# A change to a kernel

A Trainium2 kernel in Tile. Each change is traced through the code before it is run; then its result is given, and at the end why.

## The inputs

The reference program's inputs, by name, type and shape:

~~~text
L0_attn_a_x: float32 [4, 512, 128]
L0_attn_a_W: float32 [400, 128]
L0_attn_b_Wi: float32 [128, 128]
L0_attn_b_Wf: float32 [128, 128]
L0_attn_b_Wg: float32 [128, 128]
L0_attn_b_conv_i: float32 [128, 4]
L0_attn_b_conv_f: float32 [128, 4]
L0_attn_b_g_norm_weight: float32 [128]
L0_attn_b_Wo: float32 [128, 128]
L0_ffn_gate_w: float32 [8, 128]
L0_ffn_expert_bias: float32 [8]
L0_ffn_w1: float32 [8, 128, 352]
L0_ffn_w2: float32 [8, 352, 128]
L0_ffn_w3: float32 [8, 128, 352]
~~~

## The kernel

This version passes the check below. Parts that the changes do not touch are left out, as marked.

~~~python
from contextlib import ExitStack
import concourse.bass as bass
import concourse.tile as tile
from concourse import mybir
from concourse.masks import make_identity
from concourse._compat import with_exitstack
FP = mybir.dt.float32
BF = mybir.dt.bfloat16
I32 = mybir.dt.int32
AF = mybir.ActivationFunctionType
ALU = mybir.AluOpType
AX = mybir.AxisListType
PSUM = bass.MemoryType.PSUM
P = 128
LN_EPS = 1e-5
ATT_EPS = 1e-7
RMS_EPS = 1e-5
NEG = -1.0e30
LOW = -3.0e38
ET = mybir.EngineType
BIAS = {"PE": 0.0, "DVE": 0.3, "ACT": 0.0, "POOL": 0.0, "SP": 0.0}
class Val:
    def __init__(self, kind, tile=None):
        self.kind, self.t = kind, tile
        self.users, self.end, self.slot = 0, 0.0, None
        self.parts = {}
class Op:
    def __init__(self, engs, fn, vals, pri, late, size, table):
        self.engs, self.fn, self.vals, self.pri, self.late = engs, fn, vals, pri, late
        self.size, self.table = size, table
        self.preds, self.succs, self.waits = set(), [], 0
        self.ready, self.fin, self.eng = 0.0, 0.0, None
class Plan:
    HOP = 0.2
    LULL, PART, FILL = 0.6, 0.7, 0.22
    def __init__(self, slots, pairs):
        self.free = {k: [[0.0, t] for t in ts] for k, ts in slots.items()}
        self.pairs = [[0.0, 0.0, t] for t in pairs]
        self.ops = []
        self.table = "ln"
        self.sent = 0
        self.log, self.fills = [], []
    def op(self, engs, fn, r=(), w=(), pri=0.0, late=None, after=(), hold=(), size=0.0,
           table=None):
        vals = list(hold)
        for v in hold:
            v.users += 1
        o = Op(dict(engs), fn, vals, pri, late, size, table)
        o.preds.update(after)
        for how, items in ((0, r), (1, w)):
            for it in items:
                v, part = it if isinstance(it, tuple) else (it, None)
                if v not in vals:
                    vals.append(v)
                    v.users += 1
                hit = v.parts if part is None else [p for p in (part, None) if p in v.parts]
                for p in hit:
                    o.preds.update(v.parts[p][0])
                    if how:
                        o.preds.update(v.parts[p][1])
        for how, items in ((0, r), (1, w)):
            for it in items:
                v, part = it if isinstance(it, tuple) else (it, None)
                if how:
                    if part is None:
                        v.parts = {}
                    v.parts[part] = ([o], [])
                else:
                    if part is None and v.parts:
                        for p in v.parts:
                            v.parts[p][1].append(o)
                    else:
                        v.parts.setdefault(part, ([], []))[1].append(o)
        o.preds.discard(o)
        self.ops.append(o)
        return o
    def room(self, v):
# ... lines 78 to 82 left out
        elif v.kind == "b2":
            got = [
                (max(p[0], p[1]), False, i, 0)
                for i, p in enumerate(self.pairs) if p[0] is not None and p[1] is not None
            ]
        else:
            got = [(s[0], False, i, 0) for i, s in enumerate(self.free[v.kind]) if s[0] is not None]
        return got
    def pick(self, v, t):
        got = self.room(v)
        return min((max(a, t), sib, a, i, h) for a, sib, i, h in got)
    def take(self, v, t):
        at, _, _, i, h = self.pick(v, t)
        if v.kind == "b1":
            v.t = self.pairs[i][2][:, h, :]
            self.pairs[i][h] = None
        elif v.kind == "b2":
            v.t = self.pairs[i][2]
            self.pairs[i][0] = self.pairs[i][1] = None
        else:
            v.t = self.free[v.kind][i][1]
            self.free[v.kind][i][0] = None
        v.slot = (i, h)
    def give(self, v):
        i, h = v.slot
        if v.kind == "b1":
            self.pairs[i][h] = v.end
        elif v.kind == "b2":
            self.pairs[i][0] = self.pairs[i][1] = v.end
        else:
            self.free[v.kind][i][0] = v.end
    def run(self):
# ... lines 115 to 118 left out
        ready = sorted((o for o in self.ops if not o.waits), key=lambda o: o.pri)
        clock = {"PE": 0.0, "DVE": 2.1, "ACT": 3.6, "POOL": 0.0, "SP": 0.0}
        left = len(self.ops)
        moved = 0.0
        while left:
            best = self.choose(ready, clock, True) or self.choose(ready, clock, False)
            assert best, [(o.pri, [v.kind for v in o.vals if v.kind and v.slot is None]) for o in ready]
            start, o, e = best
            ready.remove(o)
            if e == "PE":
                self.lull(clock[e], start)
            for v in o.vals:
# ... lines 131 to 138 left out
            if o.late is not None and e in ("SP", "ACT"):
                moved = max(moved, clock[e]) + o.size
                o.fin = moved + o.late
            o.fn({"PE": self.nc.tensor, "DVE": self.nc.vector, "ACT": self.nc.scalar,
                  "POOL": self.nc.gpsimd, "SP": self.nc.sync}[e])
            if e == "POOL":
                self.sent = max(0, self.sent - 1)
            self.log.append((start, clock[e], e, o))
# ... lines 147 to 160 left out
    def lull(self, t0, t1):
        n = int(((t1 - t0) * self.PART - 0.1) / self.FILL)
        free = [(p[h], i, h) for i, p in enumerate(self.pairs) for h in range(2)
                if p[h] is not None and p[h] <= t0 + 0.1]
        if t1 - t0 < self.LULL or n < 1 or t0 < 2.5 or not free:
            return
        _, i, h = min(free)
        for _ in range(n):
            self.nc.tensor.matmul(self.pairs[i][2][:, h, 0 : self.idle.shape[1]], self.idle, self.idle,
                                  start=True, stop=True)
        self.pairs[i][h] = t0 + n * self.FILL
        self.fills.append((t0, t1, n))
    def choose(self, ready, clock, keep):
# ... lines 174 to 176 left out
        for o in ready:
            at = o.ready
            need = [v for v in o.vals if v.kind and v.slot is None]
            ok = True
            if need:
# ... lines 182 to 184 left out
                for v in need:
                    if not self.room(v):
                        ok = False
                n2 = [v for v in need if v.kind == "b2"]
                if ok and len(n2) > 1 and len(self.room(n2[0])) < len(n2):
                    ok = False
                if not ok:
                    if keep and at <= now + 2.0:
                        kept |= groups
                    continue
                if len(n2) > 1:
                    at = max(at, sorted(a for a, _, _, _ in self.room(n2[0]))[len(n2) - 1])
                for v in need:
                    at = max(at, self.pick(v, at)[0])
            e = min(o.engs, key=lambda e: max(clock[e], at) + o.engs[e] + BIAS[e])
            cand[e].append((max(clock[e], at), o))
        best = None
        for e, cs in cand.items():
# ... lines 203 to 232 left out
):
    nc = tc.nc
    B, T, C = x.shape
    NB = T // P
    NH = W.shape[0] - 3 * C
    HS = C // NH
    HV = HS + 1
    NG = NH // 4
    NE, _, HID = w1.shape
    CK = conv_i.shape[1]
    PAD = CK - 1
    FCH = [(f, min(P, HID - f)) for f in range(0, HID, P)]
    NF_ = len(FCH)
    HD = NF_ * P
    assert C == P
    HT = B // 2 * NB
    ALL = (2 * HT * P + NE * (P - 1)) // P
    NS = min(most, ALL)
    tagn = "all" if over is None else ""
    GR = 4
    RW = C + 1
    NROW = 2 * HT * P
    FIRST, PER = 12, 1
    assert T == 4 * P and C == P and HS == 8 and NH == 16
    const = ctx.enter_context(tc.tile_pool(name="const", bufs=1))
    psum = ctx.enter_context(tc.tile_pool(name="psum", bufs=1, space=PSUM))
    def tile_of(shape, nm, dt=FP):
        return const.tile(shape, dt, tag=nm, name=nm)
    def many(nm, n, shape, dt=FP):
        return [tile_of(shape, f"{nm}{k}", dt) for k in range(n)]
    banks = psum.tile([P, 8, T], FP, tag="ps", name="ps")
    pairs_ps = [banks[:, 2 * k : 2 * k + 2, :] for k in range(4)]
    vt = many("v", 2, [P, NB, NH // 2, 3, HV])
    ot = many("vo", 2, [P, 6, NH // 2, 3, HV])
    gst = [tile_of([P, 2, 4, T], f"gst{k}", BF) for k in range(2)]
    padt = many("pd", 4, [P, PAD + T])
    xkt = many("xk", 4, [P, NB, RW])
    wst = many("ws", 6, [P, HID + HD])
    plan = Plan(
        {
            "k2": many("k2_", 16, [P, T]),
            "k4": many("k4_", 6, [P, 2 * T]),
            "dec": many("dec", 3, [P, 2 * T]),
            "v": vt, "vo": ot, "gs": gst, "pad": padt,
            "ws": wst,
            "ab": many("ab", 3, [P, P]),
            "lq": many("lq", 2, [P, 2, NB * NH]),
            "rest": many("rest", 2, [P, NB * NH]),
            "G3": many("G3_", 2, [P, 3, NB * NH], BF),
            "GT": many("GT_", 2, [NB * NH, 3, P], BF),
            "st": many("st", 6, [P, NB, 10]),
            "yb": many("yb", 3, [P, 2, NB * 4 * 2 * HV]),
# ... lines 285 to 291 left out
            "h2": many("h2_", 6, [P, 2, NB * NE]),
            "hot": many("hot", 2, [P, NB + 1, NE], BF),
        },
        pairs_ps,
    )
    plan.nc = nc
    op = plan.op
    def fixed(shape, nm, dt=FP):
        return Val(None, tile_of(shape, nm, dt))
    def new(kind):
        return Val(kind)
    def ve(n, ps=False):
        return 0.12 + n * (0.00098 if ps else 0.0009)
    def act(n):
        return 0.215 + n * 0.00071
    def pool(n):
        return 0.3 + n * 0.0019
    def either(n):
        return {"DVE": ve(n, True), "ACT": act(n)}
    def flex(n):
        return {"DVE": ve(n) + 0.1, "POOL": pool(n)}
    def pe(n, passes=2):
        return passes * (0.03 + n * 0.0008)
    def pb(n):
        return 0.03 + n * 0.0006
    def copy(e, dst, src):
        if e is nc.scalar:
            e.copy(dst, src)
        else:
            e.tensor_copy(dst, src)
    def fours(t):
        return t.rearrange("p (n c) -> p n c", n=NB)
    xs = [fixed([P, NB, C], f"x{b}") for b in range(B)]
    wnat = new("k2")
    wT = fixed([P, 4, P], "wT")
    wfk = fixed([P, CK, C], "wfk")
    gnat = fixed([NE, C], "gnat")
    gT = fixed([P, NE], "gT")
    bias8 = fixed([P, NE], "bias8")
    we = fixed([P, NF_, NE, C], "we")
    hw = fixed([P, 4, C], "hw")
    cw = fixed([P, 2, CK], "cw")
    gn = fixed([P, 1], "gn")
    gn2 = fixed([P, 1], "gn2")
    zero = fixed([P, RW], "zero")
    ident, ones, upto, after_, negm = (
        fixed([P, P], nm) for nm in ("ident", "ones", "upto", "after", "negm")
    )
    negm4 = fixed([P, 4, P], "negm4", BF)
    identb, upto_b, ones_b = (fixed([P, P], nm, BF) for nm in ("identb", "upto_b", "ones_b"))
    mhalf, aeps = fixed([P, 1], "mhalf"), fixed([P, 1], "aeps")
    kidx, jidx, eidx = fixed([P, NB], "kidx"), fixed([P, NS], "jidx"), fixed([P, NE], "eidx")
    hsel = fixed([P, NG], "hsel")
    slots_v = [Val(None, t) for t in vt + ot + gst + padt + xkt]
    slots_w = [Val(None, t) for t in wst]
    xg = [Val(None, tc.dram_tile([ALL * P, RW], FP, name=f"xg{tagn}{k}")) for k in range(4)]
    yg = [Val(None, tc.dram_tile([NROW, C], FP, name=f"yg{tagn}{k}")) for k in range(4)]
    plan.idle = ones.t
    def sp(fn, r=(), w=(), pri=0.0, late=2.2, after=(), cost=0.5, size=0.1, q="SP"):
        return op({q: cost}, fn, r, w, pri, late, after, size=size)
    PRE, LATER, INIT = -5000.0, -4000.0, -2500.0
    sp(lambda e: e.dma_start(out=xs[0].t, in_=x[0].rearrange("(n p) c -> p n c", p=P)),
       w=[xs[0]], pri=PRE, size=1.3)
    sp(lambda e: (
        e.dma_start(out=fours(wnat.t)[:, 0:3, :], in_=W[0 : 3 * C, :].rearrange("(k p) c -> p k c", p=P)),
        e.dma_start(out=fours(wnat.t)[:NH, 3, :], in_=W[3 * C : 3 * C + NH, :]),
    ), w=[wnat], pri=PRE + 1, cost=1.0, size=1.0)
    for b in range(1, B):
        sp(lambda e, b=b: e.dma_start(out=xs[b].t, in_=x[b].rearrange("(n p) c -> p n c", p=P)),
           w=[xs[b]], pri=PRE + 2 + b, size=1.3)
    def pl(fn, r=(), w=(), pri=PRE, n=128):
        return op({"POOL": pool(n)}, fn, r, w, pri)
    pl(lambda e: make_identity(nc, ident.t), w=[ident], n=300)
    pl(lambda e: e.affine_select(
        out=upto.t, in_=ones.t, pattern=[[1, P]], compare_op=ALU.is_ge, fill=0.0,
        base=0, channel_multiplier=-1), r=[ones], w=[upto], pri=PRE + 2)
    pl(lambda e: e.affine_select(
        out=after_.t, in_=ones.t, pattern=[[-1, P]], compare_op=ALU.is_gt, fill=0.0,
        base=0, channel_multiplier=1), r=[ones], w=[after_], pri=PRE + 3)
    op({"DVE": 0.2}, lambda e: e.memset(mhalf.t, -0.5), w=[mhalf], pri=PRE - 1)
    op({"DVE": 0.2}, lambda e: e.memset(aeps.t, ATT_EPS), w=[aeps], pri=PRE + 1)
    op({"DVE": ve(P)}, lambda e: e.tensor_scalar(negm.t, upto.t, -NEG, NEG, ALU.mult, ALU.add),
       r=[upto], w=[negm], pri=INIT)
    op({"DVE": ve(T)}, lambda e: e.tensor_copy(
        negm4.t, negm.t.unsqueeze(1).to_broadcast([P, 4, P])), r=[negm], w=[negm4], pri=INIT)
    op({"DVE": ve(P)}, lambda e: e.tensor_copy(identb.t, ident.t), r=[ident], w=[identb], pri=INIT)
    op({"DVE": ve(P)}, lambda e: e.tensor_reduce(
        hsel.t, ident.t.rearrange("p (j g d) -> p g j d", g=NG, d=HS), AX.XY, ALU.add),
       r=[ident], w=[hsel], pri=INIT)
    for k, t in enumerate(padt):
        pl(lambda e, t=t: e.memset(t[:, 0:PAD], 0.0), w=[slots_v[6 + k]], n=32, pri=-600.0)
    for k, t in enumerate(xkt):
        pl(lambda e, t=t, k=k: e.iota(
            t[:, :, C : C + 1].rearrange("p n o -> p (n o)").bitcast(I32), pattern=[[P, NB]],
            base=k % 2 * HT * P + k // 2 * T, channel_multiplier=1), w=[slots_v[10 + k]], n=32, pri=-600.0)
    pl(lambda e: (
        e.memset(zero.t[:, 0:C], 0.0),
        e.iota(zero.t[:, C : C + 1].bitcast(I32), pattern=[[0, 1]], base=NROW,
               channel_multiplier=0),
    ), w=[zero], n=128, pri=LATER + 1)
    for k, t in enumerate(wst):
        pl(lambda e, t=t: e.memset(t[:, 2 * HID :], 0.0), w=[slots_w[k]], n=32, pri=-600.0)
    pl(lambda e: e.memset(ones_b.t, 1.0), w=[ones_b], n=64, pri=-600.0)
    op({"DVE": ve(P)}, lambda e: e.tensor_tensor(upto_b.t, upto.t, ident.t, ALU.subtract),
       r=[upto, ident], w=[upto_b], pri=-600.0)
    pl(lambda e: e.iota(kidx.t, pattern=[[P, NB]], base=0, channel_multiplier=0,
                        allow_small_or_imprecise_dtypes=True), w=[kidx], n=32, pri=-600.0)
    pl(lambda e: e.iota(jidx.t, pattern=[[1, NS]], base=0, channel_multiplier=0,
                        allow_small_or_imprecise_dtypes=True), w=[jidx], n=32, pri=-600.0)
    pl(lambda e: e.iota(eidx.t, pattern=[[1, NE]], base=-NE, channel_multiplier=0,
                        allow_small_or_imprecise_dtypes=True), w=[eidx], n=32, pri=-600.0)
    def initial(mark):
        for k, t in enumerate(vt):
            op({"POOL": 1.2}, lambda e, t=t: (
                e.memset(t, 0.0), e.memset(t[:, :, :, 0::2, HS:HV], 1.0)),
               w=[slots_v[k]], pri=INIT + 20 * k, after=mark)
        for k, t in enumerate(ot):
            op({"POOL": 1.3}, lambda e, t=t: e.memset(t, 0.0), w=[slots_v[2 + k]],
               pri=INIT + 1 + 20 * k, after=mark)
        for k, t in enumerate(gst):
            for u in range(2):
                op({"DVE": 1.76}, lambda e, t=t, u=u: e.memset(t[:, u], 1.0 - 2.0 * u),
                   w=[(slots_v[4 + k], u)], pri=INIT + 2 + u + 20 * k, after=mark)
    warm = new("b1")
    for k in range(14):
        op({"PE": 0.45}, lambda e: e.matmul(
            warm.t[:, 0:P], ones.t, ones.t, start=True, stop=True), r=[ones], w=[warm], pri=INIT)
    pw = new("b1")
    op({"PE": 0.8}, lambda e: [
        e.transpose(fours(pw.t)[:, k, :], fours(wnat.t)[:, k, :], ident.t) for k in range(3)
    ] + [e.transpose(fours(pw.t)[:, 3, :NH], fours(wnat.t)[:NH, 3, :], ident.t[:NH, :NH])],
       r=[wnat, ident], w=[pw], pri=PRE)
    op({"ACT": act(400)}, lambda e: (
        e.copy(wT.t[:, 0:3, :], fours(pw.t)[:, 0:3, :]), e.copy(wT.t[:, 3, :NH], fours(pw.t)[:, 3, :NH])
    ), r=[pw], w=[wT], pri=PRE)
    def later(mark):
        a = [mark]
        sp(lambda e: (
            e.dma_start(out=gnat.t, in_=gate_w),
            e.dma_start(out=bias8.t, in_=expert_bias.partition_broadcast(P)),
        ), w=[gnat, bias8], pri=LATER, after=a, cost=1.0)
        sp(lambda e: (
            e.dma_start(out=cw.t[:, 0, :], in_=conv_i), e.dma_start(out=cw.t[:, 1, :], in_=conv_f),
            e.dma_start(out=gn.t, in_=g_norm.unsqueeze(1)),
        ), w=[cw, gn], pri=LATER + 1, after=a, cost=1.5)
        for k, w in enumerate((Wi, Wf, Wg, Wo)):
            sp(lambda e, k=k, w=w: e.dma_start(out=hw.t[:, k, :], in_=w), w=[(hw, k)],
               pri=LATER + 2 + k, after=a, size=0.4)
        big = []
        def piece(fn, r, w, size, pri):
            big.append(sp(fn, r=r, w=w, pri=pri, size=size, after=a + big[-1:]))
        def cleared(k):
            n = (NS + 2) // 3
            for c in range(0, NS, n):
                m = min(n, NS - c)
                piece(lambda e, c=c, m=m, k=k: e.dma_start(
                    out=xg[k].t[c * P : (c + m) * P].rearrange("(n p) c -> p n c", p=P),
                    in_=zero.t.unsqueeze(1).to_broadcast([P, m, RW])),
                    [zero], [(xg[k], c)], 2.5, LATER + 10 + k)
        cleared(0)
        for x_ in range(0, NE, 2):
            for k, (f0, fn) in enumerate(FCH):
                piece(lambda e, k=k, f0=f0, fn=fn, x_=x_: e.dma_start(
                    out=we.t[:fn, k, x_ : x_ + 2, :],
                    in_=w2[x_ : x_ + 2, f0 : f0 + fn, :].rearrange("e f c -> f e c")),
                    [], [(we, (k, x_))], 1.0, LATER + 11)
        for k in range(1, 4):
            cleared(k)
        pw2 = new("b1")
        op({"PE": 0.2}, lambda e: e.transpose(pw2.t[:, 0:NE], gnat.t, ident.t[:NE, :NE]),
           r=[gnat, ident], w=[pw2], pri=LATER)
        op({"DVE": 0.2}, lambda e: e.tensor_copy(gT.t, pw2.t[:, 0:NE]), r=[pw2], w=[gT], pri=LATER)
        op({"DVE": 0.2}, lambda e: e.tensor_scalar(gn2.t, gn.t, -0.5, None, ALU.mult),
           r=[gn], w=[gn2], pri=LATER)
        dg = new("k2")
        op({"POOL": pool(T)}, lambda e: e.tensor_tensor(
            dg.t.rearrange("p (k c) -> p k c", k=CK),
            ident.t.unsqueeze(1).to_broadcast([P, CK, C]),
            cw.t[:, 1, :].unsqueeze(2).to_broadcast([P, CK, C]), ALU.mult),
           r=[ident, cw], w=[dg], pri=-600.0)
        pc = new("b1")
        op({"PE": pe(T)}, lambda e: e.matmul(pc.t, ones.t, dg.t, start=True, stop=True),
           r=[ones, dg], w=[pc], pri=-600.0)
        op({"DVE": ve(T, True)}, lambda e: e.tensor_tensor(
            wfk.t, pc.t.rearrange("p (k c) -> p k c", k=CK),
            hw.t[:, 1, :].unsqueeze(1).to_broadcast([P, CK, C]), ALU.mult),
           r=[pc, hw], w=[wfk], pri=-600.0)
    def normed(b, dst, part, pri, start=()):
        st = new("st")
        xb = xs[b]
        for n in range(NB):
            op({"DVE": 0.21}, lambda e, n=n: e.bn_stats(st.t[:, n, 0:6], xb.t[:, n, :]),
               r=[xb], w=[(st, n)], pri=pri, after=start)
        op({"DVE": 0.3}, lambda e: [e.bn_aggr(st.t[:, n, 6:8], st.t[:, n, 0:6]) for n in range(NB)],
           r=[st], w=[st], pri=pri)
        op({"POOL": 1.4}, lambda e: (
            e.tensor_scalar(st.t[:, :, 8], st.t[:, :, 7], LN_EPS, None, ALU.add),
            e.tensor_tensor(st.t[:, :, 9], st.t[:, :, 8], mhalf.t[:, 0:1].to_broadcast([P, NB]), ALU.pow),
        ), r=[st, mhalf], w=[st], pri=pri)
        op({"DVE": 0.2}, lambda e: e.scalar_tensor_tensor(
# ... lines 492 to 500 left out
        return last
    def turned(src, part, dst, at, pri):
        ps = new("b1")
        op({"PE": 0.46}, lambda e: [
            e.transpose(ps.t[:, n * P : (n + 1) * P],
                        src.t[:, part * T + n * P : part * T + (n + 1) * P], ident.t)
            for n in range(NB)
        ], r=[(src, part * NB + n) for n in range(NB)] + [ident], w=[ps], pri=pri, hold=[dst])
        op(either(T), lambda e: copy(e, dst.t[:, at : at + T], ps.t), r=[ps], w=[(dst, part)], pri=pri)
    pairs = [(i, j) for j in range(NB - 1) for i in range(j + 1, NB)]
    NF = NB - 1
# ... lines 512 to 515 left out
    def gates(b, pri):
# ... lines 517 to 524 left out
        qT, kf, lq, v = new("k2"), new("k2"), new("lq"), new("v")
        op({"PE": 2 * pe(T)}, lambda e: [
            e.matmul(pp.t[:, w, :], wT.t[:, w, :], xnT.t, start=True, stop=True) for w in range(2)
        ], r=[wT, xnT], w=[pp], pri=pri, hold=[qT, kf])
        pr = new("b2")
        wg = wT.t.rearrange("p k c -> p (k c)")[:, 2 * P : 3 * P + NH]
        p4 = lambda: pr.t.rearrange("p k (u c) -> p (k u) c", u=2)
        op({"PE": 1.05}, lambda e: [
            e.matmul(p4()[:, n, 0 : P + NH], xnT.t[:, n * P : (n + 1) * P], wg, start=True, stop=True)
            for n in range(NB)
# ... lines 535 to 544 left out
        lns.append(op({"ACT": 0.6}, lambda e: (
            e.activation(lq.t[:, 1, :], lq.t[:, 1, :], AF.Exp),
            e.activation(lq.t[:, 1, :], lq.t[:, 1, :], AF.Ln, bias=ones.t[:, 0:1]),
        ), r=[lq, ones], w=[lq], pri=pri))
        for n in range(NB):
            op(either(P), lambda e, n=n: copy(
                e, v.t[:, n, :, 0::2, 0:HS],
                p4()[:, n, 0:P].rearrange("p (m e d) -> p m e d", e=2, d=HS)),
               r=[pr] + slots_v[0:2], w=[(v, n)], pri=pri)
        op({"DVE": 0.2}, lambda e: e.tensor_tensor(
            lq.t[:, 0, :], lq.t[:, 0, :], lq.t[:, 1, :], ALU.subtract), r=[lq], w=[lq], pri=pri)
        pg = new("b1")
        G3, rest, ab = new("G3"), new("rest"), new("ab")
        op({"PE": 0.9}, lambda e: (
            e.matmul(pg.t[:, 0:n0], upto.t, lq.t[:, 0, :], start=True, stop=True),
            e.matmul(pg.t[:, n0 : n0 + n1], after_.t, lq.t[:, 0, 0:n1], start=True, stop=True),
            e.matmul(pg.t[:, n0 + n1 : n0 + n1 + n2], ones.t, lq.t[:, 0, NH : NH + n2],
                     start=True, stop=True),
        ), r=[upto, after_, ones, lq], w=[pg], pri=pri, hold=[G3, rest, ab])
        gv = lambda t: t.rearrange("p (g j n) -> p g j n", g=NG, n=NB)
        ge = lambda: pg.t[:, 0:n0].rearrange("p (n j g) -> p g j n", n=NB, g=NG)
        op({"DVE": 0.85}, lambda e: (
            e.tensor_copy(gv(G3.t[:, 0, :]), ge()),
# ... lines 568 to 574 left out
        p3v = lambda: p3.t[0 : NB * NH, 0 : 3 * P].rearrange("p (r t) -> p r t", r=3)
        op({"PE": 0.35}, lambda e: [
            e.matmul(p3v()[:, k, :], G3.t[:, k, :], identb.t, start=True, stop=True) for k in range(3)
        ], r=[G3, identb], w=[p3], pri=pri, hold=[GT])
        op(either(3 * P), lambda e: copy(e, GT.t, p3v()), r=[p3], w=[GT], pri=pri)
        gd = Val(None, tc.dram_tile([NB * NH, 3, P], BF, name=f"gd{tagn}{b}"))
        sp(lambda e: e.dma_start(out=gd.t, in_=GT.t), r=[GT], w=[gd], pri=pri)
        gs = new("gs")
        mark = None
        for n in range(NB):
            rows = lambda n=n: gd.t.rearrange("(h n) r t -> n r h t", n=NB)[n]
            for u in range(2):
                r0 = 32 * n + 3 * u
                mark = sp(lambda e, r0=r0, u=u, rows=rows: e.dma_start(
                    out=gs.t[r0 : r0 + 3, u].rearrange("p g (j t) -> p (g j) t", t=P), in_=rows()),
                   r=[gd, (slots_v[4], u), (slots_v[5], u)], w=[(gs, (n, u))], pri=pri + 0.1 * n)
        o = new("vo")
        a4 = lambda: ab.t.rearrange("p (k m e) -> p k m e", m=NH // 2, e=2)
        for k, (i, j) in enumerate(pairs):
            near = i == j + 1
            by = NF + j if near else 2 * NF + i - 2
            op({"POOL": 0.5, "DVE": 0.3}, lambda e, k=k, j=j, near=near, by=by: e.tensor_tensor(
                o.t[:, k, :, 0::2, :],
                v.t[:, j, :, 0::2, :] if near else o.t[:, k - 1, :, 0::2, :],
                a4()[:, by, :, :].unsqueeze(3).to_broadcast([P, NH // 2, 2, HV]), ALU.mult),
               r=[ab] + ([(v, j)] if near else [(o, k - 1)]) + slots_v[2:4], w=[(o, k)], pri=pri + 0.2)
        made[b] = (qT, kf, v, o, ab, gs)
        return mark
    ROUND = (((0, 0, 4),), ((1, 1, 3), (3, 3, 1)), ((2, 2, 2),))
    AT = {(t, 0): (0, t * P) for t in range(NB)}
    AT.update({(1, 1): (1, 0), (2, 1): (1, P), (3, 1): (1, 2 * P), (3, 3): (1, 3 * P)})
    AT.update({(2, 2): (2, 0), (3, 2): (2, P)})
    accs = {}
    def attend(b, g, pri):
        qT, kf, v, o, ab, gs = made[b]
        m, ev = g // 2, g % 2
        n_ = 4 * b + g
        start = [done[n_ - 2]] if n_ > 1 else []
        kT = new("k2")
        op({"POOL": 1.56, "DVE": 0.42}, lambda e: e.tensor_scalar(
            kT.t, kf.t, hsel.t[:, g : g + 1], None, ALU.mult), r=[kf, hsel], w=[kT], pri=pri - 1.0, after=start)
        dec = [new("dec") for _ in range(2)]
        def decay(half):
            pd = new("b2")
            def go(e):
                for k in range(2):
                    e.matmul(pd.t[:, k, :], identb.t, negm4.t, start=True, stop=False)
                for hh in range(4):
                    for k in range(2):
                        r, t = 32 * (2 * half + k), slice(hh * P, (hh + 1) * P)
                        e.matmul(pd.t[:, k, t], gs.t[r : r + 6, 0, g, t], gs.t[r : r + 6, 1, g, t],
                                 start=False, stop=(hh == 3))
            op({"PE": 1.0}, go, r=[identb, negm4] + [(gs, (2 * half + k, u)) for k in range(2) for u in range(2)],
               w=[pd], pri=pri - 0.4, after=start, hold=[dec[half]])
            exps.append(op({"ACT": act(2 * T)}, lambda e: e.activation(
                dec[half].t, pd.t.rearrange("p k t -> p (k t)"), AF.Exp),
               r=[pd], w=[dec[half]], pri=pri - 1.4, table=("ln", "exp")))
        tiles = {}
        def scores(rnd, pri):
            n = sum(tn for _, _, tn in ROUND[rnd]) * P
            sps = [new("b2") for _ in range(2)]
            pas = [new("k4" if n == T else "k2") for _ in range(2)]
            def go(e):
                c = 0
                for s, t0, tn in ROUND[rnd]:
                    for hh in range(4):
                        r = slice(32 * hh, 32 * hh + 32)
                        e.matmul(sps[hh // 2].t[:, hh % 2, c : c + tn * P],
                                 kT.t[r, s * P : (s + 1) * P], qT.t[r, t0 * P : (t0 + tn) * P],
                                 start=True, stop=True)
                    c += tn * P
            op({"PE": 0.9 * n / T + 0.05}, go, r=[kT, qT], w=sps, pri=pri, after=start, hold=pas)
            for pr in range(2):
                pa = pas[pr]
                view = lambda pa=pa: pa.t.rearrange("p (u c) -> p u c", u=2)
                tiles[rnd, pr] = (pa, view)
                op({"DVE": ve(2 * n, True) + 0.02, "ACT": act(2 * n) - 0.05}, lambda e, pr=pr, view=view: (
                    e.activation(view(), sps[pr].t[:, :, 0:n], AF.Abs)
                    if e is nc.scalar else e.tensor_scalar(
                        view().bitcast(I32), sps[pr].t[:, :, 0:n].bitcast(I32), 0x7FFFFFFF, None,
                        ALU.bitwise_and)
                ), r=[sps[pr]], w=[pa], pri=pri + 0.05)
                op({"ACT": act(2 * n)}, lambda e, pa=pa: e.activation(
                    pa.t, pa.t, AF.Square, bias=aeps.t), r=[pa, aeps], w=[(pa, "o"), (pa, "d")],
                   pri=pri + 0.05)
            return n
        def fade(rnd, pr, pri):
            pa, view = tiles[rnd, pr]
            hs = slice(2 * pr, 2 * pr + 2)
            dv = lambda h: dec[h].t.rearrange("p (k h c) -> p k h c", k=2, h=4)
            if rnd == 1:
                for k in range(2):
                    op(flex(2 * P), lambda e, k=k: e.tensor_tensor(
                        view()[:, :, 3 * k * P : (3 * k + 1) * P],
                        view()[:, :, 3 * k * P : (3 * k + 1) * P], dv(k)[:, 1, hs, :], ALU.mult),
                       r=[dec[k], (pa, "d")], w=[(pa, ("d", k))], pri=pri)
            else:
                op(flex(2 * P), lambda e: e.tensor_tensor(
                    view()[:, :, 0:P], view()[:, :, 0:P], dv(rnd // 2)[:, 0, hs, :], ALU.mult),
                   r=[dec[rnd // 2], (pa, "d")], w=[(pa, "d")], pri=pri)
        if ev == 0:
            accs[b, m] = (new("b1"), new("b1"))
        od, oo = accs[b, m]
        def values(jobs, pri):
            same = jobs[0][0] == jobs[0][1]
            acc = od if same else oo
            def go(e):
                for i, j in jobs:
                    rnd, c = AT[i, j]
                    for hh in range(4):
                        rows = slice(32 * hh, 32 * hh + 2 * HV)
                        p = tiles[rnd, hh // 2][1]()[:, hh % 2, c : c + P]
                        s = v.t[:, i] if same else o.t[:, pairs.index((i, j))]
                        s = s[:, 2 * hh + m].rearrange("p k w -> p (k w)")
                        s = s[:, HV * ev : HV * ev + 2 * HV]
                        if same:
                            e.matmul(od.t[rows, i * P : (i + 1) * P], s, p,
                                     start=(ev == 0 and i == 0), stop=(ev == 1),
                                     skip_group_check=True)
                        else:
                            e.matmul(oo.t[rows, (i - 1) * P : i * P], s, p,
                                     start=(ev == 0 and (i, j) == (1, 0)),
                                     stop=(ev == 1 and j == i - 1), skip_group_check=True)
            need = []
            for i, j in jobs:
                rnd = AT[i, j][0]
                for pr in range(2):
                    part = "o" if not same else ("d", i // 2) if rnd == 1 else "d"
                    need.append((tiles[rnd, pr][0], part))
            return op({"PE": 0.26 * len(jobs)}, go, r=need + [v if same else o], w=[acc], pri=pri)
        decay(0)
        for rnd in range(3):
# ... lines 707 to 727 left out
        p8 = lambda: pt.t.rearrange("p k (n c) -> p (k n) c", c=P)
        op({"PE": 0.35}, lambda e: [
            e.transpose(p8()[:, NB + i, :], oos.t[:, i * P : (i + 1) * P], ident.t) for i in range(NF)
        ], r=[oos, ident], w=[(pt, 1)], pri=pri, hold=[yb])
        op({"PE": 0.46}, lambda e: [
            e.transpose(p8()[:, i, :], ods.t[:, i * P : (i + 1) * P], ident.t) for i in range(NB)
        ], r=[ods, ident], w=[(pt, 0)], pri=pri, hold=[yb])
        W2 = 2 * HV
        ptv = lambda: p8().rearrange("p n (h w) -> p n h w", h=4)
        y4 = lambda: yb.t[:, 0, :].rearrange("p (n h w) -> p n h w", n=NB, h=4)
        yo = lambda: yb.t[:, 1, 0 : NF * 4 * W2].rearrange("p (n h w) -> p n h w", n=NF, h=4)
        op({"DVE": 0.35}, lambda e: e.tensor_tensor(
# ... lines 740 to 742 left out
            .rearrange("p n (h m e) -> p (n h) m e", h=4, e=2)[:, :, m, :]
            .unsqueeze(3).to_broadcast([P, 4 * NF, 2, HV]), ALU.mult),
           r=[(pt, 1), ab], w=[(yb, 1)], pri=pri)
        op({"DVE": 0.2}, lambda e: e.tensor_copy(y4()[:, 0], ptv()[:, 0, :, 0:W2]),
           r=[(pt, 0)], w=[(yb, 0)], pri=pri)
        op({"DVE": 0.4}, lambda e: e.tensor_tensor(
            y4()[:, 1:], ptv()[:, 1:NB, :, 0:W2], yo(), ALU.add),
           r=[(pt, 0), (yb, 1)], w=[(yb, 0)], pri=pri)
# ... lines 751 to 755 left out
        op({"DVE": 0.45}, lambda e: e.tensor_tensor(
            yv()[:, :, :, 0:HS], yv()[:, :, :, 0:HS],
            rc().unsqueeze(3).to_broadcast([P, 4 * NB, 2, HS]), ALU.mult),
           r=[(yb, 1), (yb, 0)], w=[(yb, 0)], pri=pri)
        op({"DVE": 0.65}, lambda e: e.tensor_tensor(
# ... lines 761 to 764 left out
    def spaced(e):
        if plan.sent:
            e.memset(dummy, 0.0)
        plan.sent = 2
    def seqs(q):
        return list(range(q * B // 2, (q + 1) * B // 2))
# ... lines 771 to 773 left out
    def route(gen, q, i, pri):
        nm = f"{gen}_{q}"
        xn, xnT = new("k2"), new("k2")
        normed(seqs(q)[i], xn, 0, pri)
        turned(xn, 0, xnT, 0, pri)
        pl_ = new("b1")
        g3 = lambda t: t[:, 0 : NB * NE].rearrange("p (n e) -> p n e", e=NE)
        op({"PE": 0.95}, lambda e: [
            e.matmul(pl_.t[:, n * NE : (n + 1) * NE], xnT.t[:, n * P : (n + 1) * P], gT.t,
                     start=True, stop=True) for n in range(NB)
        ], r=[xnT, gT], w=[pl_], pri=pri)
        def wide(c):
            return c.unsqueeze(2).to_broadcast([P, NB, NE])
        def each(c):
            return c.unsqueeze(1).to_broadcast([P, NB, NE])
        def sm():
            return new("sm")
        def dve(fn, r, w, pri=pri, cost=0.2):
            return op({"DVE": cost}, fn, r, w, pri=pri)
        sc, mx, key, best, tmp, tk, mk, tp = (sm() for _ in range(8))
        hots, hot = new("h2"), new("hot")
        hot1, hot2 = (lambda: hots.t[:, 0]), (lambda: hots.t[:, 1])
        both = lambda t: g3(t).unsqueeze(1).to_broadcast([P, 2, NB, NE])
        h4 = lambda v: v.t.rearrange("p k (n e) -> p k n e", e=NE)
        k2 = lambda v: v.t[:, 0 : 2 * NB].rearrange("p (k n) -> p k n", k=2)
# ... lines 799 to 825 left out
        def ranks(e):
            hf = hot.t.rearrange("p n e -> p (n e)")
            e.matmul(pp.t[:, 0 : (NB + 1) * NE], upto_b.t, hf, start=True, stop=False)
            for mm in range(NB):
                e.matmul(
                    pp.t[:, (mm + 1) * NE : (NB + 1) * NE].rearrange("p (n e) -> p n e", e=NE), ones_b.t,
                    hot.t[:, mm, :].unsqueeze(1).to_broadcast([P, NB - mm, NE]),
                    start=False, stop=(mm == NB - 1))
        op({"PE": 0.27}, ranks, r=[hot, upto_b, ones_b], w=[pp], pri=pri)
        xk = [new(f"xk{2 * i + k}") for k in range(2)]
        sel = new("h2")
        dve(lambda e: e.tensor_tensor(h4(sel), both(sc.t), h4(hots), ALU.mult), [sc, hots], [sel])
        dve(lambda e: e.tensor_reduce(k2(mk), h4(sel), AX.X, ALU.add), [sel], [mk])
        for k in range(2):
            op({"ACT": 1.25, "DVE": ve(T) + 0.1}, lambda e, k=k: (
                [e.activation(xk[k].t[:, n, 0:C], xn.t[:, n * P : (n + 1) * P], AF.Copy,
                              scale=mk.t[:, k * NB + n : k * NB + n + 1]) for n in range(NB)]
                if e is nc.scalar else e.tensor_tensor(
                    xk[k].t[:, :, 0:C], fours(xn.t), k2(mk)[:, k].unsqueeze(2).to_broadcast([P, NB, C]),
                    ALU.mult)), r=[xn, mk] + slots_v[10:14], w=[xk[k]], pri=pri + 0.5)
        tots = lambda: pp.t[:, NB * NE : (NB + 1) * NE]
        cm, nb, end, place = (sm() for _ in range(4))
        c3 = lambda: cm.t[:, 0 : NE * NB].rearrange("p (e n) -> p e n", n=NB)
        def blocks(count, r):
            dve(lambda e: e.tensor_tensor(
                c3(), count().unsqueeze(2).to_broadcast([P, NE, NB]),
                kidx.t.unsqueeze(1).to_broadcast([P, NE, NB]), ALU.is_gt), [r, kidx], [cm])
            dve(lambda e: e.tensor_reduce(ce(nb), c3(), AX.X, ALU.add), [cm], [nb])
            dve(lambda e: e.tensor_tensor_scan(
                ce(end), ones.t[:, 0:NE], ce(nb), 0.0, ALU.mult, ALU.add), [ones, nb], [end])
        def owners(last, ex):
            past = new("big")
            p3 = lambda: past.t.rearrange("p (j e) -> p j e", e=NE)
            dve(lambda e: e.tensor_tensor(
                p3(), jidx.t.unsqueeze(2).to_broadcast([P, NS, NE]),
                ce(last).unsqueeze(1).to_broadcast([P, NS, NE]), ALU.is_ge), [jidx, last], [past],
                pri=pri + 2, cost=0.35)
            dve(lambda e: e.tensor_reduce(ex.t[:, 0:NS], p3(), AX.X, ALU.add), [past], [ex],
                pri=pri + 2, cost=0.35)
        if i == 0:
# ... lines 866 to 868 left out
            dve(lambda e: e.scalar_tensor_tensor(
                g3(place.t), each(ce(sub)), float(P), g3(pp.t), ALU.mult, ALU.add), [sub, pp], [place])
            base, free, ex0 = sm(), sm(), sm()
            dve(lambda e: e.scalar_tensor_tensor(
                ce(base), ce(sub), float(P), tots(), ALU.mult, ALU.add), [sub, pp], [base], pri=pri + 2)
            dve(lambda e: e.scalar_tensor_tensor(
                ce(free), ce(nb), float(P), tots(), ALU.mult, ALU.subtract), [nb, pp], [free], pri=pri + 2)
            owners(end, ex0)
            firsts[nm] = (base, free, end, ex0)
        else:
            base, free, end0, ex0 = firsts[nm]
            rem, over_, go = sm(), sm(), sm()
            dve(lambda e: e.tensor_tensor(ce(rem), tots(), ce(free), ALU.subtract), [pp, free], [rem])
            blocks(lambda: ce(rem), rem)
            dve(lambda e: e.tensor_tensor(g3(over_.t), g3(pp.t), each(ce(free)), ALU.is_ge), [pp, free], [over_])
            dve(lambda e: e.tensor_tensor(ce(go), ce(end), ce(nb), ALU.subtract), [end, nb], [go])
            dve(lambda e: e.scalar_tensor_tensor(
                ce(go), ce(go), end0.t[:, NE - 1 : NE], ce(end0), ALU.add, ALU.subtract), [go, end0], [go])
            dve(lambda e: e.tensor_tensor(g3(over_.t), g3(over_.t), each(ce(go)), ALU.mult), [over_, go], [over_])
            dve(lambda e: e.scalar_tensor_tensor(
                g3(place.t), g3(over_.t), float(P), g3(pp.t), ALU.mult, ALU.add), [over_, pp], [place])
            dve(lambda e: e.tensor_tensor(g3(place.t), g3(place.t), each(ce(base)), ALU.add), [place, base], [place])
        at, slot = new("h2"), new("sl")
        dve(lambda e: e.tensor_tensor(h4(at), both(place.t), h4(hots), ALU.mult), [place, hots], [at])
        dve(lambda e: e.tensor_reduce(k2(tp), h4(at), AX.X, ALU.add), [at], [tp])
        dve(lambda e: e.tensor_copy(slot.t, tp.t[:, 0 : 2 * NB]), [tp], [slot])
        xgv = xg[2 * (gen - 1) + q]
        offs, puts, ins = routed.setdefault((gen, q), (new("of"), [], []))
        def put(e, n, k):
            spaced(e)
            d = e.indirect_dma_start(
                out=xgv.t, out_offset=bass.IndirectOffsetOnAxis(ap=slot.t[:, k * NB + n : k * NB + n + 1], axis=0),
                in_=xk[k].t[:, n, :], in_offset=None)
            tc.declare_no_dep(d.ins, group=f"put_{tagn}{nm}", reason="no two tokens have the same place")
            tc.add_to_no_dep_group(f"put_{tagn}{nm}", d.ins)
            ins.append(d.ins)
        for n in range(NB):
            for k in range(2):
                puts.append(op({"POOL": 1.25}, lambda e, n=n, k=k: put(e, n, k),
                               r=[xk[k], slot, xgv], late=1.6,
                               pri=CH[q] + 10.0 - 2 * i if gen == 2 else pri + 4 - 3 * i))
# ... lines 910 to 927 left out
    def turn(gen, q, j):
        n = FIRST + j // PER
        return [done[min(n, B * NG - 1)]] if (gen, q) == (1, 0) else []
    def experts(gen, q, pri):
        nm = f"{gen}_{q}"
        offs, puts, pins = routed[gen, q]
        xgv, ygv = xg[2 * (gen - 1) + q], yg[2 * (gen - 1) + q]
# ... lines 935 to 938 left out
        for u in range((NS + GR - 1) // GR):
# ... lines 940 to 942 left out
            def load(e, xb=xb, u=u, n=n):
                ld = e.dma_start(
                    out=xb.t[:, 0:n, :],
                    in_=xgv.t[u * GR * P : (u * GR + n) * P, :].rearrange("(n p) c -> p n c", p=P))
                for i in pins:
                    tc.add_manual_dep(
                        ld.ins, i.name,
                        mybir.DependencyInfo(mybir.DependencyClass.Sync, mybir.DependencyReason.DATA),
                        reason="every row is in its place")
            sp(load, r=[xgv], w=[xb], pri=p0 - 4.0, after=puts, size=1.3)
            px = new("b1")
            op({"PE": 0.11 * n}, lambda e, xb=xb, px=px, n=n: [
                e.transpose(px.t[:, k * P : (k + 1) * P], xb.t[:, k, 0:C], ident.t) for k in range(n)
            ], r=[xb, ident], w=[px], pri=p0 - 1.0, hold=[xT])
            op(either(n * P), lambda e, px=px, xT=xT, n=n: copy(e, xT.t[:, 0 : n * P], px.t[:, 0 : n * P]),
               r=[px], w=[xT], pri=p0 - 1.0)
            for k in range(n):
                j = u * GR + k
                pj = pri + 0.75 * j
                if j % 2 == 0:
                    def load_regs(e, j=j):
                        m = min(2, NS - j)
                        _, vals = nc.values_load_multi_w_load_instructions(
                            offs.t[0:1, j : j + m], engines=[ET.PE], min_val=0,
                            max_val=(NE - 1) * C, skip_runtime_bounds_check_because=why)
                        for d in range(m):
                            regs[j + d] = nc.s_assert_within(
                                vals[d], 0, (NE - 1) * C, skip_runtime_bounds_check_because=why)
                    rl = op({"PE": 0.1}, load_regs, r=[offs], pri=pj - 1.5,
                            after=seconds[j - 6 : j - 5] if j >= 6 else [])
                    def load_rows(e, j=j):
                        m = min(2, NS - j)
                        _, vals = nc.values_load_multi_w_load_instructions(
                            offs.t[0:1, j : j + m], engines=[ET.SP], min_val=0,
                            max_val=(NE - 1) * C, skip_runtime_bounds_check_because=why)
                        for d in range(m):
                            rows[j + d] = nc.s_assert_within(
                                vals[d], 0, (NE - 1) * C, skip_runtime_bounds_check_because=why)
# ... lines 981 to 999 left out
                    op({"DVE": ve(HD, True)}, lambda e, ph=ph, th=th, sl=sl: e.scalar_tensor_tensor(
                        sl.t[:, 0:HD], th.t[:, 0:HD], 1.0, ph.t[:, 0, 0:HD], ALU.add, ALU.mult),
                       r=[th, ph], w=[sl], pri=pj)
# ... lines 1003 to 1006 left out
                op({"DVE": ve(HD, True) + 0.03}, lambda e, ph=ph, sl=sl, hT=hT: e.tensor_tensor(
                    hT.t[:, 0:HD], sl.t[:, 0:HD], ph.t[:, 1, 0:HD], ALU.mult),
                   r=[sl, ph], w=[hT], pri=pj)
# ... lines 1010 to 1020 left out
                def scatter(e, k=k, xb=xb, y=y):
                    spaced(e)
                    d = e.indirect_dma_start(
                        out=ygv.t, out_offset=bass.IndirectOffsetOnAxis(
                            ap=xb.t[:, k, C : C + 1].bitcast(I32), axis=0),
                        in_=y.t, in_offset=None, bounds_check=NROW - 1, oob_is_err=False)
                    tc.declare_no_dep(d.ins, group=f"row_{tagn}{nm}", reason="no two results have the same row")
                    tc.add_to_no_dep_group(f"row_{tagn}{nm}", d.ins)
                    sins.append(d.ins)
                scat.append(op({"POOL": 1.05}, scatter, r=[y, xb], pri=pj - 0.3, late=2.3))
        sent[gen, q] = (scat, sins)
    def combine(gen, q, i, pri, store):
        scat, sins = sent[gen, q]
        ygv, b = yg[2 * (gen - 1) + q], seqs(q)[i]
        for k in range(2):
            yk = new("k2")
            def load(e, k=k, yk=yk):
                r0 = k * HT * P + i * T
                ld = e.dma_start(
                    out=fours(yk.t), in_=ygv.t[r0 : r0 + T, :].rearrange("(n p) c -> p n c", p=P))
                for s in sins:
                    tc.add_manual_dep(
                        ld.ins, s.name,
                        mybir.DependencyInfo(mybir.DependencyClass.Sync, mybir.DependencyReason.DATA),
                        reason="every result is in its row")
            sp(load, r=[ygv], w=[yk], pri=pri, after=scat, size=1.3, q="ACT" if store and k else "SP")
            op(flex(T) if store else {"DVE": ve(T)}, lambda e, yk=yk: e.tensor_tensor(xs[b].t, xs[b].t, fours(yk.t), ALU.add),
               r=[yk, xs[b]], w=[xs[b]], pri=pri)
# ... lines 1049 to 1072 left out
                op({"DVE": 0.75}, lambda e, k=k: e.scalar_tensor_tensor(
                    cf.t[:, PAD - k : T], pf.t[:, 0 : T - PAD + k], cw.t[:, 1, k : k + 1], cf.t[:, PAD - k : T],
                    ALU.mult, ALU.add), r=[pf, cw, cf], w=[cf], pri=pri)
# ... lines 1076 to 1082 left out
            op({"DVE": 0.75}, lambda e, k=k: e.scalar_tensor_tensor(
                acc.t[:, PAD - k : T], pi.t[:, 0 : T - PAD + k], cw.t[:, 0, k : k + 1], acc.t[:, PAD - k : T],
                ALU.mult, ALU.add), r=[pi, cw, acc], w=[acc], pri=pri)
# ... lines 1086 to 1092 left out
        op({"DVE": ve(T)}, lambda e: e.scalar_tensor_tensor(
            u.t, ft.t, -1.0, u.t, ALU.add, ALU.mult), r=[ft, u], w=[u], pri=pri)
        op({"DVE": 1.1}, lambda e: e.tensor_tensor_scan(o.t, fg.t, u.t, 0.0, ALU.mult, ALU.add),
           r=[fg, u], w=[o], pri=pri)
# ... lines 1097 to 1099 left out
        op({"DVE": ve(T)}, lambda e: e.scalar_tensor_tensor(
            sg.t, o.t, gn2.t, sg.t, ALU.mult, ALU.mult), r=[o, gn2, sg], w=[sg], pri=pri)
# ... lines 1102 to 1112 left out
        op({"DVE": 0.2}, lambda e: e.tensor_scalar(
            rv(0), pss.t[:, 0:NB], 1.0 / (4 * C), RMS_EPS, ALU.mult, ALU.add), r=[pss], w=[rr], pri=pri)
        op({"POOL": 1.1}, lambda e: e.tensor_tensor(
            rv(1), rv(0), mhalf.t[:, 0:1].to_broadcast([P, NB]), ALU.pow), r=[rr, mhalf], w=[rr], pri=pri)
        for n in range(NB):
            op({"DVE": ve(P, True)}, lambda e, n=n: e.scalar_tensor_tensor(
                xs[b].t[:, n, :], pq.t[:, cols(n)], rv(1)[:, n : n + 1], xs[b].t[:, n, :],
                ALU.mult, ALU.add), r=[pq, rr, (xs[b], None) if n == 0 else (xs[b], ("n", n))],
               w=[(xs[b], None) if n == 0 else (xs[b], ("n", n))], pri=pri)
    if over is not None:
        op({"DVE": 0.1}, lambda e: e.memset(over[0], 0.0), w=[over_v], pri=INIT)
    with tc.manual_schedule():
# ... lines 1125 to 1130 left out
        mark = gates(0, -3000.0)
        later(mark)
        CH = (-1000.0, -500.0)
# ... lines 1134 to 1152 left out
            op({"DVE": 0.2}, lambda e: e.tensor_scalar(over[1], over[0], float(NS), None, ALU.is_gt),
               r=[over_v], w=[over_v], pri=1000.0)
        plan.run()
def kernel_body(tc, *aps):
    nc = tc.nc
    with tc.tile_pool(name="over", bufs=1) as pool:
        over = [pool.tile([P, 1], dt, tag=nm, name=nm) for nm, dt in (("over", FP), ("redo", I32))]
        block_pass(tc, 20, over, *aps)
        redo = nc.values_load(over[1][0:1, 0:1], min_val=0, max_val=1,
                              skip_runtime_bounds_check_because="the flag is 0 or 1")
        with tc.If(redo > 0):
            block_pass(tc, 23, None, *aps)
_INS = [
# ... lines 1166 to 1169 left out
_OUTS = [((4, 512, 128), "float32")]
def kernel(**inputs):
# ... lines 1172 to 1178 left out
    for name in _INS:
        a = _np.ascontiguousarray(inputs[name])
        arrays[f"in_{name}_dram"] = a
        args.append(nc.dram_tensor(f"in_{name}_dram", a.shape, _mybir.dt.from_np(a.dtype), kind="ExternalInput").ap())
    for i, (shape, dtype) in enumerate(_OUTS):
        dt = _mybir.dt.from_np(_np.dtype(dtype))
        args.append(nc.dram_tensor(f"out_{i}_dram", shape, dt, kind="ExternalOutput").ap())
# ... lines 1186 to 1191 left out
~~~

## The check

Each version is built for the chip and then run in the instruction-level simulator with its race detector on. The run must end, and the outputs must be finite and agree with the reference within bounds. A version can fail by a data race, a semaphore race, a deadlock, NaN or inf, wrong values, a read of memory that it has not written, or a refusal by the build. The simulator fills memory that was never written with NaN and refuses most reads of bytes that still belong to an earlier tile. Tile gives a tile its slot at its first write; tiles of one tag take their slots in the order in which the code first writes them, while other ready work may be reordered; a deadlock over slots is found when the kernel is built. The race detector takes semaphore waits and drains, with what follows from them, as order. Queue order serves between TensorE's matmuls and transposes, except in the row-tile case below; on another engine it does not order a compute instruction's write after an earlier compute instruction's read, whatever the distance. It also counts as data races, when nothing orders them, two engines on one PSUM bank and 32-partition quadrant, reads included; two matmuls from different row tiles of one tiling mode into one bank and quadrant; and two Pool instructions in which different Q7 cores both read or both write the same 16 partitions, the cores being counted from each operand's start partition. A wait on an engine's compute instruction covers its earlier compute instructions. Most reads of SBUF or PSUM bytes last written under another tensor's name are refused, padding included.

## Change 1, to the kernel above

~~~diff
--- before.py
+++ after.py
@@ -334,10 +334,9 @@
     gn = fixed([P, 1], "gn")
     gn2 = fixed([P, 1], "gn2")
     zero = fixed([P, RW], "zero")
-    ident, ones, upto, after_, negm = (
-        fixed([P, P], nm) for nm in ("ident", "ones", "upto", "after", "negm")
+    ident, ones, upto, after_ = (
+        fixed([P, P], nm) for nm in ("ident", "ones", "upto", "after")
     )
-    negm4 = fixed([P, 4, P], "negm4", BF)
     identb, upto_b, ones_b = (fixed([P, P], nm, BF) for nm in ("identb", "upto_b", "ones_b"))
     mhalf, aeps = fixed([P, 1], "mhalf"), fixed([P, 1], "aeps")
     kidx, jidx, eidx = fixed([P, NB], "kidx"), fixed([P, NS], "jidx"), fixed([P, NE], "eidx")
@@ -370,10 +369,6 @@
         base=0, channel_multiplier=1), r=[ones], w=[after_], pri=PRE + 3)
     op({"DVE": 0.2}, lambda e: e.memset(mhalf.t, -0.5), w=[mhalf], pri=PRE - 1)
     op({"DVE": 0.2}, lambda e: e.memset(aeps.t, ATT_EPS), w=[aeps], pri=PRE + 1)
-    op({"DVE": ve(P)}, lambda e: e.tensor_scalar(negm.t, upto.t, -NEG, NEG, ALU.mult, ALU.add),
-       r=[upto], w=[negm], pri=INIT)
-    op({"DVE": ve(T)}, lambda e: e.tensor_copy(
-        negm4.t, negm.t.unsqueeze(1).to_broadcast([P, 4, P])), r=[negm], w=[negm4], pri=INIT)
     op({"DVE": ve(P)}, lambda e: e.tensor_copy(identb.t, ident.t), r=[ident], w=[identb], pri=INIT)
     op({"DVE": ve(P)}, lambda e: e.tensor_reduce(
         hsel.t, ident.t.rearrange("p (j g d) -> p g j d", g=NG, d=HS), AX.XY, ALU.add),
@@ -617,18 +612,20 @@
         def decay(half):
             pd = new("b2")
             def go(e):
-                for k in range(2):
-                    e.matmul(pd.t[:, k, :], identb.t, negm4.t, start=True, stop=False)
                 for hh in range(4):
                     for k in range(2):
                         r, t = 32 * (2 * half + k), slice(hh * P, (hh + 1) * P)
                         e.matmul(pd.t[:, k, t], gs.t[r : r + 6, 0, g, t], gs.t[r : r + 6, 1, g, t],
-                                 start=False, stop=(hh == 3))
-            op({"PE": 1.0}, go, r=[identb, negm4] + [(gs, (2 * half + k, u)) for k in range(2) for u in range(2)],
+                                 start=True, stop=True)
+            op({"PE": 0.5}, go, r=[(gs, (2 * half + k, u)) for k in range(2) for u in range(2)],
                w=[pd], pri=pri - 0.4, after=start, hold=[dec[half]])
             exps.append(op({"ACT": act(2 * T)}, lambda e: e.activation(
                 dec[half].t, pd.t.rearrange("p k t -> p (k t)"), AF.Exp),
                r=[pd], w=[dec[half]], pri=pri - 1.4, table=("ln", "exp")))
+            op({"POOL": 1.25}, lambda e: e.affine_select(
+                out=dec[half].t.rearrange("p (u c) -> p u c", c=P), in_=dec[half].t.rearrange("p (u c) -> p u c", c=P),
+                pattern=[[0, 8], [1, P]], compare_op=ALU.is_ge, fill=0.0, base=0, channel_multiplier=-1),
+               r=[dec[half]], w=[dec[half]], pri=pri - 1.2)
         tiles = {}
         def scores(rnd, pri):
             n = sum(tn for _, _, tn in ROUND[rnd]) * P
~~~

### Trace

1. The diff, hunk by hunk.
   - Hunk 1 drops the fixed tiles `negm` [128,128] fp32 and `negm4` [128,4,128] bf16. `ident, ones, upto, after_` stay.
   - Hunk 2 drops the two DVE ops that filled them.
   - Hunk 3, `decay(half)`: drops two K=128 matmuls that laid -1e30 over `pd` (kind "b2", two banks). The gate matmuls go from `start=False, stop=(hh == 3)` to `start=True, stop=True`. `identb` and `negm4` leave the read list, and the PE cost goes from 1.0 to 0.5.
   - Hunk 4, same function: adds a Pool `affine_select` in place on `dec[half]` (kind "dec", 3 slots, [128,1024] fp32), with fill 0.0, after the ACT `Exp`.

2. Are removed names still read? In the printed lines `negm` was read only to build `negm4`, and `negm4` only by `decay`. `upto` is still written by Pool and read by the `pg` matmul and `upto_b`. `identb` is still read by the `p3` matmuls. SBUF use only shrinks: 512 B plus 1024 B per partition are returned.

3. Do four `start=True` matmuls in one bank destroy each other? For half=0, k=0 the operands are rows 0..5 and the target is bank k=0, columns 0:128, 128:256, 256:384, 384:512 for hh=0..3. For k=1 they are rows 32..37 and the other bank. Each start clears the written bits of the whole bank, not the data, as the Trainium skill's PSUM page states. No later matmul adds to those columns, so the four 128-column results remain. Together they fill all 512 fp32, so ACT reads no unwritten byte.

4. Do different row tiles meet in one bank? Half 0 uses row tile 0 for bank k=0 and row tile 32 for bank k=1. Half 1 uses 64 and 96 the same way. Within one `pd` each bank has one row tile. An earlier holder of the bank written from other row tiles, such as `scores` with rows 32*hh, has a DVE or ACT reader before `give`. The next writer follows that reader. A `lull` filler uses `self.idle`, all 128 rows, which is another tiling mode. The removed identity matmuls used to be first to meet the earlier reader. Now each gate matmul overwrites a part of the bank, and Tile tracks overlap by bank, so the wait moves to the first gate matmul. No PSUM race appears.

5. Are the `gs` reads covered? The read list still names `(gs, (2 * half + k, u))` for k=0,1 and u=0,1. Those are the DMA writes into `gs.t[r0 : r0 + 3, u]`, r0 = 32n + 3u. Rows outside each write hold +1 for u=0 and -1 for u=1 from `initial`. Hence rows r..r+2 give -G_s and rows r+3..r+5 give G_t. The value is G_t - G_s.

6. Is the select's triangle right? The predicate value is t - s: base 0, channel multiplier -1 over partition s, step 1 over the last dimension, step 0 over 8 groups. The groups are k=0,1 times hh=0..3. For s=0 all t stay; for s=64 t=64..127 stay; for s=127 only t=127 stays. This is the triangle of `upto`, and the diagonal is kept. The sizes 8*128 and 1024 agree. Both operands are SBUF, legal for Pool, and the instruction form is the one that builds `upto`.

7. Is the added Pool op ordered? `r=[dec[half]], w=[dec[half]]` makes it follow the `Exp` and precede `fade`, which reads `dec[k]` or `dec[rnd // 2]`. On Pool the in-place access stays on the same partitions, so each Q7 core touches its own 16. A `fade` on Pool reads those same partitions; on DVE it is a cross-engine dependency that Tile follows. The previous holder's readers finish before the `Exp` writes the slot.

8. Can slots lock up? The new op takes no new kind. It becomes one more user of `dec[half]`, already taken through `hold` by the PE op. Its only predecessor is the `Exp`, so it can always be placed. The `dec` slot is released later, but no cycle forms. `exps` still holds the ACT op; its unseen use cannot be judged here, and the `dec` value itself carries the data order.

9. What does `Exp` now see above the diagonal? Before, s > t had -1e30 added, so the result was 0. Now it is exp(G_t - G_s) with s > t. `G` comes from `pg` through `upto`: a cumulative sum of `lq.t[:, 0, :]` over one block of 128 tokens. The printed part of `lq` is `Exp`, then `Ln` with bias 1, then `lq0 - lq1`: the form of z - ln(1 + exp z), a log of a sigmoid, never positive. Thus G falls with the token, and G_t - G_s for s > t is a positive sum of up to 127 terms.

10. How large? At z=0 each term is ln 2 = 0.693. For t=0, s=127 the sum is 127 * 0.693 = 88.03. fp32 exp overflows above about 88.72. With z symmetric about zero the mean term exceeds 0.693: for unit spread it is about 0.81, a sum near 102. Even a spread of 0.2 gives a mean near 0.698 and a sum near 88.7 with a deviation about 1. Over 4 sequences, 4 blocks and 16 heads, 256 such corners are computed, so some almost surely pass 88.72. The lines that make z are partly left out, so a bias or scale there is not excluded.

11. Does the infinity reach the result? The kept side, s <= t, has exponent <= 0 and stays finite. The select replaces rather than multiplies by its description (`fill=0.0`), so +inf at s > t would become 0 and inf * 0 would not arise. The final output would then be right. Nevertheless `dec` holds +inf between the ACT and Pool ops, written by a real instruction. The check's fault class includes inf on the way. The Trainium skill does not say whether the simulator inspects each instruction's result.

12. Weighing. Bank sharing, start flags, triangle, slot count and ordering all close. The sole open place is the unmasked `Exp`: an infinity is nearly certain in the upper triangle if the gates have no strong positive bias. If intermediates are examined, the first `decay` activation fails before the select runs. If only outputs are, the select cleans it and the version passes. The forecast leans to the infinity being met at that `Exp`, with a pass as the serious alternative.

Verdict before the run: it produces NaN or inf (chance of passing: 42 in 100).

### Result

The version produced NaN or inf.

~~~text
NonfiniteError: dt.float32@ps_66_set+3072:[[4096, 128], [1, 1024]]_acted has 2103 nonfinite elements, 1.604461669921875%
~~~

## Trying a fix

Step 12 holds: the message's `ps` +3072, 128 by 1024, is the two-bank `pd` under `Exp`, with 2103 of 131072 results nonfinite. The exponent needs an upper bound of 0 before `Exp`; Pool cannot read PSUM, so a DVE `min` while leaving PSUM supplies it.

~~~diff
--- before.py
+++ after.py
@@ -620,7 +620,10 @@
             op({"PE": 0.5}, go, r=[(gs, (2 * half + k, u)) for k in range(2) for u in range(2)],
                w=[pd], pri=pri - 0.4, after=start, hold=[dec[half]])
+            op({"DVE": ve(2 * T, True)}, lambda e: e.tensor_scalar(
+                dec[half].t, pd.t.rearrange("p k t -> p (k t)"), 0.0, None, ALU.min),
+               r=[pd], w=[dec[half]], pri=pri - 1.4)
             exps.append(op({"ACT": act(2 * T)}, lambda e: e.activation(
-                dec[half].t, pd.t.rearrange("p k t -> p (k t)"), AF.Exp),
-               r=[pd], w=[dec[half]], pri=pri - 1.4, table=("ln", "exp")))
+                dec[half].t, dec[half].t, AF.Exp),
+               r=[dec[half]], w=[dec[half]], pri=pri - 1.4, table=("ln", "exp")))
             op({"POOL": 1.25}, lambda e: e.affine_select(
                 out=dec[half].t.rearrange("p (u c) -> p u c", c=P), in_=dec[half].t.rearrange("p (u c) -> p u c", c=P),
~~~

Every exponent is now at most 0, so `Exp` gives 0 to 1. Kept entries are nonpositive apart from rounding, and the select still clears the others. `pd` loses its last reader at the DVE op, and `dec[half]` is already held, so no slot is added. The risks are a schedule shifted by the extra DVE op, a hidden order or slot fault in left-out lines, and the unprinted use of `ALU.min`. They weigh less than the direct cure. Chance of passing: 84 in 100.

The patched version passed the check.

The run confirms that bounding the exponent at 0 before `AF.Exp` removes the overflow, and that `ALU.min` is accepted by the build; it did not test the select alone, and the patched version was not run on a chip. The patch cures the fault. It gives up the direct read of `pd` by ACT for a DVE pass over 1024 PSUM columns. The same `min` written back into `pd` would be another place; it was not tried.

## Why change 1 failed

The rule that decides the case comes from the message: the activation's own result must be finite, even where a later instruction overwrites it. Before the change the `negm4` matmul protected these lines, since it added -1e30 to `pd` wherever s > t before `AF.Exp` read it.

On a chip the select may replace inf by 0.0, leaving a right result; not run.

The trace in hindsight. The forecast was right, by the right cause. Steps 9, 10 and 12 decided it and hold, except for a name: steps 9 and 12 call the side s > t above the diagonal or the upper triangle, while in `pd`, with s on the partitions and t along the columns, it lies below the diagonal. Step 1 miscounts the hunks: the diff has three, and its "Hunk 4" is part of the third. The form of z in steps 9 and 10 rested on left-out lines and an assumed spread; the failure fits it. The result settles step 11's doubt: the simulator inspects the activation's own result, before the select can clear it. The patched version, which changes only what `AF.Exp` is given and where it reads it, passed.

To carry over. When a mask moves from before an exponential to after it, bound the exponent on the discarded side wherever it can overflow, since this check rejects inf in the activation's own result even if a later select overwrites it.
